# A change to a kernel

A Trainium2 kernel in raw Bass. Each change is traced through the code before it is run; then its result is given, and at the end why.

## The inputs

From the reference program:

~~~python
kernel_name = 'mk_xattn_ffn_d2_seqx_r8_2e4a65'
~~~

The reference program's inputs, by name, type and shape:

~~~text
x: float32 [16, 128, 128]
ctx_768: float32 [16, 128, 96]
L0_xattn_wq: float32 [128, 128]
L0_xattn_bq: float32 [128]
L0_xattn_wk: float32 [96, 128]
L0_xattn_bk: float32 [128]
L0_xattn_wv: float32 [96, 128]
L0_xattn_bv: float32 [128]
L0_xattn_wo: float32 [128, 128]
L0_xattn_bo: float32 [128]
L0_ffn_gate_w: float32 [8, 128]
L0_ffn_We: float32 [8, 128, 128]
L1_xattn_Wq: float32 [128, 1024]
L1_xattn_Wk: float32 [96, 1024]
L1_xattn_Wv: float32 [96, 1024]
L1_xattn_Wo: float32 [1024, 128]
L1_xattn_bo: float32 [128]
L1_xattn_q_down: float32 [128, 32]
L1_xattn_q_up: float32 [32, 1024]
L1_xattn_q_alpha: float32 [1]
L1_xattn_k_down: float32 [96, 32]
L1_xattn_k_up: float32 [32, 1024]
L1_xattn_k_alpha: float32 [1]
L1_xattn_v_down: float32 [96, 32]
L1_xattn_v_up: float32 [32, 1024]
L1_xattn_v_alpha: float32 [1]
L1_xattn_o_down: float32 [1024, 32]
L1_xattn_o_up: float32 [32, 128]
L1_xattn_o_alpha: float32 [1]
L1_xattn_Wk_ipa: float32 [96, 1024]
L1_xattn_Wv_ipa: float32 [96, 1024]
L1_ffn_router_w1: float32 [128, 128]
L1_ffn_router_w2: float32 [128, 16]
L1_ffn_w1: float32 [16, 128, 256]
L1_ffn_w2: float32 [16, 128, 256]
L1_ffn_w3: float32 [16, 256, 128]
~~~

## The kernel

This version passes the check below. Parts that the changes do not touch are left out, as marked.

~~~python
from contextlib import ExitStack
import concourse.bass as bass
from concourse import mybir
F32 = mybir.dt.float32
BF16 = mybir.dt.bfloat16
I32 = mybir.dt.int32
ALU = mybir.AluOpType
ACT = mybir.ActivationFunctionType
X = mybir.AxisListType.X
B, S, D = 16, 128, 128
C = 96
H = 16
D0 = D // H
D1 = 64
ID = H * D1
RANK = 32
IPA = 4
ORG = S - IPA
# ... lines 19 to 23 left out
CH = 4
NCH = H // CH
BANK = 512
def named(make, prefix, names):
    return type(prefix, (), {name: make(f"{prefix}_{name}") for name in names.split()})
def after(eng, sem, value):
    if not isinstance(value, int) or value >= 1:
        eng.wait_ge(sem, value)
# ... lines 32 to 47 left out
def build_program(nc, T, out):
    with ExitStack() as ctx:
        def sb(name, shape, dt=F32):
            return ctx.enter_context(nc.sbuf_tensor(name, shape, dt))
        def sem(name):
            return ctx.enter_context(nc.semaphore(name))
        bank = [ctx.enter_context(nc.psum_tensor(f"bank{n}", [128, BANK], F32)) for n in range(8)]
        MAXB = bank[0]
        SCB = bank[1:3]
        OB = bank[3:5]
        PB = bank[5:7]
        TB = bank[7]
        def blocks(b_, rows=128):
            return b_[0:rows, :].rearrange("p (g n) -> p g n", g=CH)
        ident = sb("ident", [128, 128])
        ident_bf = sb("ident_bf", [128, 128], BF16)
        pick = sb("pick", [128, H, 128], BF16)
# ... lines 65 to 72 left out
        class Arena:
            def __init__(self, name, size):
                self.tile, self.size = sb(name, [128, size]), size
                self.again()
            def again(self):
                self.at = 0
            def take(self, shape, dt=F32):
                rows, dims = shape[0], shape[1:]
                n = 1
                for d in dims:
                    n *= d
                words = n if dt in (F32, I32) else n // 2
                assert self.at + words <= self.size, (self.at + words, self.size)
                flat = self.tile[0:rows, self.at:self.at + words]
                self.at += words
                if dt != F32:
                    flat = flat.bitcast(dt)
# ... lines 90 to 105 stand in the diff
        o0T = sb("o0T", [64, 2, 2, 128])
        rsum0 = sb("rsum0", [64, 2, 2, 128])
        hmask = sb("hmask", [128, H])
        v1 = late.take([128, 2, H, D1 + 1])
        negmax = sb("negmax", [128, 128], BF16)
        negmaxT = sb("negmaxT", [128, 2, 128], BF16)
        pT = sb("pT", [128, 2, CH, 128])
        rsum = sb("rsum", [128, 2, H])
        o = sb("o", [128, 2, ID])
        oT = sb("oT", [128, 2, 8, 128])
        wq0 = early.take([D, D])
        wk0 = early.take([C, D])
        bq0 = sb("bq0", [128, 1])
# ... lines 119 to 125 left out
        we = early.take([D, E0, D])
# ... lines 127 to 131 left out
        negtop = sb("negtop", [128, 2, 1])
        ew = sb("ew", [128, 2, E0])
        wsum = sb("wsum", [128, 2, 1])
        ffn_w = sb("ffn_w", [128, 2, E0])
        ys = early.take([128, 2, E0, D])
# ... lines 137 to 142 stand in the diff
        alpha = sb("alpha", [128, 4])
        ipa_k = late.take([D, B, H * IPA])
        ipa_v = sb("ipa_v", [H * IPA, B, D])
        ipa_s = sb("ipa_s", [128, 2, H, IPA])
        ipa_max = sb("ipa_max", [128, 2, H])
        ipa_sum = sb("ipa_sum", [128, 2, H])
        ipa_pT = sb("ipa_pT", [H * IPA, 2, 128])
        early.again()
        wki = early.take([C, ID])
        wvi = early.take([C, ID])
        down = early.take([128, 3, RANK])
        down_o = early.take([128, 8, RANK])
        downT = early.take([RANK, 3 + 8, 128])
        up = early.take([RANK, 3, ID])
        up_o = early.take([RANK, D])
        ctx_ipa = early.take([B * IPA, C])
        ctx_ipaT = early.take([C, B * IPA])
# ... lines 160 to 165 stand in the diff
        rw2 = early.take([D, E1])
        rw2_wide = early.take([D, 8 * (D + E1)])
        ew1 = early.take([D, 2, F1])
        ew2 = early.take([D, 2, F1])
        ew3 = early.take([128, 2, F1 // 128, D])
        count_i = early.take([128, 128], I32)
        count = early.take([128, 128])
        eo_all = early.take([128, B, EG, D])
        xn_all = early.take([128, B, D])
        late.again()
        xgT = late.take([D, B, E1, CAP])
        hs = late.take([128, 2, 2, 512])
        late_mark = late.at
# ... lines 179 to 185 stand in the diff
        ex_max = sb("ex_max", [128, 2, 1])
        ex_sum = sb("ex_sum", [128, 2, 1])
        top = sb("top", [128, 2, CAP])
        top_at = sb("top_at", [128, 2, CAP], mybir.dt.uint32)
        top_at_f = sb("top_at_f", [128, 2, CAP])
        slot_at = sb("slot_at", [128, B, EG])
        slot_w = sb("slot_w", [128, B, EG])
        ipa_v_dram = nc.dram_tensor("ipa_v_scratch", (B, 2 * IPA, 8, D), F32, kind="Internal").ap()
        block = ctx.enter_context(nc.Block())
        made = named(sem, "made", "consts ident pick hmask vm")
        got = named(sem, "got", "x ctx attn0 ffn0 attn1 ipa route stored")
        ln = named(sem, "ln", "stats mv veps rstd")
        phase_end = sem("phase_end")
        A = named(sem, "a", "ctx_in xn tr xc_T qk qm km v q_sb k_sb v_sb q_bf k_bf smax maxed negT negT_sb "
# ... lines 200 to 207 stand in the diff
        G = named(sem, "g", "xn row turned oh got xg")
        X1 = named(sem, "x", "w0 w1 gv silu h eo eo_act eo_dve")
        w_in = (X1.w0, X1.w1)
        Y = named(sem, "y", "row sum x_new stored")
# ... lines 212 to 214 left out
        def act_exp(act, Z, keys, width, b, j):
            act.wait_ge(Z.score, b * NCH + j + 1)
            after(act, Z.pv, b * NCH + j - 1)
            act.activation(pT[0:keys, j % 2, :, :], blocks(SCB[j % 2], keys), ACT.Exp,
                           scale=float(width) ** -0.5).then_inc(Z.exp, 1)
        def dve_max(dve, Z, f, j, column, keys):
            dve.wait_ge(Z.smax, f * NCH + j + 1)
            after(dve, Z.negT, f)
            dve.tensor_reduce(negmax[:, column:column + CH], blocks(MAXB)[:, :, 0:keys], X, ALU.max,
                              negate=True).then_inc(Z.maxed, 1)
        def dve_negmaxT(dve, Z, f, uf, width):
            dve.wait_ge(Z.negT, f + 1)
            dve.tensor_copy(negmaxT[0:width, uf, :], TB[0:width, 0:128]).then_inc(Z.negT_sb, 1)
        def dve_xn(dve, Z, b, u):
            dve.tensor_scalar(xn[:, u, :], x_all[:, b, :], mv[:, b, 0:1], rstd[:, b, :],
                              ALU.subtract, ALU.mult).then_inc(Z.xn, 1)
# ... lines 231 to 235 left out
        def pe_transpose_in(pe, Z, to, f, uf, freed):
            pe.wait_ge(Z.xn, f + 1)
            pe.wait_ge(Z.ctx_in, f + 1)
            after(pe, Z.v_sb, freed)
            pe.transpose(to[:, 0:128], xn[:, uf, :], ident[:, :])
            pe.transpose(to[0:C, 128:256], ctx_in[:, uf, :], ident[:, :]).then_inc(Z.tr, 1)
        def act_transposed_in(act, Z, of, f, uf):
            act.wait_ge(Z.tr, f + 1)
            act.activation(xT[:, uf, :], of[:, 0:128], ACT.Copy).then_inc(Z.xc_T, 1)
            act.activation(cT[:, uf, :], of[0:C, 128:256], ACT.Copy).then_inc(Z.xc_T, 1)
        def pool_ctx(pool, Z, b, u):
            after(pool, Z.tr, b - 1)
            pool.tensor_copy(ctx_in[:, u, :], ctx_all[:, b, :]).then_inc(Z.ctx_in, 1)
        def experts(eng, first, body):
            first(0, 0, 0)
# ... lines 251 to 254 left out
                body(E1 - 4 + q, EG - 1, q)
        def rw2_of(b):
            return rw2_wide[:, 128 * (b % 8):128 * (b % 8) + 128]
        def eo_got(q, half, n):
# ... lines 259 to 268 stand in the diff
            sp.dma_start(ctx_all[:, :, :], T["ctx_768"].rearrange("b s c -> s b c")).then_inc(got.ctx, 16)
            sp.dma_start(wq0[:, :], T["L0_xattn_wq"]).then_inc(got.attn0, 16)
            sp.dma_start(wk0[:, :], T["L0_xattn_wk"]).then_inc(got.attn0, 16)
            for bias, name in ((bq0, "L0_xattn_bq"), (bk0, "L0_xattn_bk")):
                sp.dma_start(bias[:, :], T[name].rearrange("(p a) -> p a", a=1)).then_inc(got.attn0, 16)
            sp.dma_start(wv0[:, :], T["L0_xattn_wv"]).then_inc(got.attn0, 16)
            sp.dma_start(bv0[:, :], T["L0_xattn_bv"].rearrange("(a n) -> a n", a=1).broadcast_to((128, D))).then_inc(got.attn0, 16)
            sp.dma_start(wo0[:, :, :], T["L0_xattn_wo"].rearrange("(a p) n -> p a n", a=2)).then_inc(got.attn0, 16)
# ... lines 277 to 285 stand in the diff
                sp.dma_start(alpha[:, n:n + 1], T[f"L1_xattn_{name}_alpha"].rearrange("(a n) -> a n", a=1)
                             .broadcast_to((128, 1))).then_inc(got.attn1, 16)
            engines_meet(sp, 1)
# ... lines 289 to 302 stand in the diff
            sp.wait_ge(W.out, 16)
            for c in range(8):
                sp.dma_start(ipa_v[8 * c:8 * c + 8, :, :], ipa_v_dram[:, :, c, :].rearrange("b r n -> r b n"))\
                    .then_inc(W.back, 16)
            engines_meet(sp, 3)
            sp.dma_start(rw1[:, :], T["L1_ffn_router_w1"]).then_inc(got.route, 16)
            sp.dma_start(rw2[:, :], T["L1_ffn_router_w2"]).then_inc(got.route, 16)
            def expert_weights(e, q):
                for slot, w in ((ew1, "L1_ffn_w1"), (ew2, "L1_ffn_w2")):
                    sp.dma_start(slot[:, q % 2, :], T[w][e, :, :]).then_inc(w_in[q % 2], 16)
# ... lines 313 to 331 left out
        def _(pool):
            pool.memset(minus_half[:, :], -0.5).then_inc(made.consts, 1)
            pool.memset(ident[:, :], 0.0).then_inc(made.ident, 1)
            pool.memset(ident_bf[:, :], 0.0).then_inc(made.ident, 1)
            pool.memset(pick[:, :, :], 0.0).then_inc(made.pick, 1)
            pool.wait_ge(made.ident, 2)
            for m in (ident, ident_bf):
                pool.affine_select(out=m[:, :], in_=m[:, :], compare_op=ALU.not_equal, fill=1.0, base=0,
                                   pattern=[[-1, 128]], channel_multiplier=1).then_inc(made.ident, 1)
            pool.memset(ones_row[:, :], 1.0).then_inc(made.ident, 1)
            for j in range(2):
                pool.wait_ge(made.pick, j + 1)
                pool.affine_select(out=pick[:, :, :], in_=pick[:, :, :], compare_op=ALU.not_equal, fill=1.0,
                                   base=-64 * j, pattern=[[-1, H], [0, 128]], channel_multiplier=1)\
                    .then_inc(made.pick, 1)
            pool.memset(hmask[:, :], 1.0).then_inc(made.hmask, 1)
            for base, way in ((0, 1), (D0 - 1, -1)):
                pool.wait_ge(made.hmask, 1 if way == 1 else 2)
                pool.affine_select(out=hmask[:, :], in_=hmask[:, :], compare_op=ALU.is_ge, fill=0.0, base=base,
                                   pattern=[[-D0 * way, H]], channel_multiplier=way).then_inc(made.hmask, 1)
            pool.memset(negmax[:, :], 0.0).then_inc(made.consts, 1)
# ... lines 353 to 357 left out
            def body(b, u):
                f, uf = b + 1, 1 - u
# ... lines 360 to 373 left out
            pool.memset(ipa_kT[:, :, :, :, :], 0.0).then_inc(W.zeros, 1)
            pool.memset(ipa_vT[:, :, :, :, :], 0.0).then_inc(W.zeros, 1)
            pool.memset(v1[:, :, :, D1:D1 + 1], 1.0).then_inc(W.zeros, 1)
            pool.memset(negmax[:, :], 0.0).then_inc(W.zeros, 1)
# ... lines 378 to 384 left out
            pool.tensor_copy(rw2_wide[:, :].rearrange("p (b n) -> p b n", b=8)[:, :, 0:E1],
                             rw2[:, :].unsqueeze(1).broadcast_to((D, 8, E1))).then_inc(R.wide, 1)
            def body(b, u):
                f, uf = b + 1, 1 - u
# ... lines 389 to 399 left out
        def _(dve):
# ... lines 401 to 424 left out
                                  rsum0[:, ut, :, :], ALU.mult).then_inc(A.o, 1)
            def body(b, u):
                f, t, uo = b + 1, b - 1, 1 - u
                if there(t):
# ... lines 429 to 435 stand in the diff
                    dve.tensor_tensor(vm[:, uo, :, :, 0:D0],
                                      PB[1][:, 0:D].rearrange("p (a h d) -> p a h d", a=2, h=8),
                                      bv0[:, :].rearrange("p (a h d) -> p a h d", a=2, h=8), ALU.add)\
                        .then_inc(A.v_sb, 1)
                if there(t):
                    dve.wait_ge(A.proj, t + 1)
                    dve_residual(dve, A, t, TB[:, 0:D])
                if there(f):
                    dve_max(dve, A, f, 0, 0, S)
# ... lines 445 to 456 left out
            dve.tensor_copy(gateT[:, :], TB[:, 0:E0]).then_inc(F.gateT, 1)
# ... lines 458 to 461 left out
            def ffn0(b, u):
# ... lines 463 to 468 left out
                other = lg[:, u, :].unsqueeze(1).broadcast_to((128, E0, E0))
                step(2, dve.tensor_reduce(negtop[:, u, :], lg[:, u, :], X, ALU.max, negate=True))
                dve.tensor_tensor(beat[:, u, :, :], other, mine, ALU.is_gt).then_inc(F.step, 1)
# ... lines 472 to 497 left out
            with dve.Fori(0, B // 2 - 1) as i:
                body(i * 2, 0)
                body(i * 2 + 1, 1)
            body(B - 2, 0)
# ... lines 502 to 508 stand in the diff
            dve.tensor_copy(downT[:, 1:3, 0:C], blocks(PB[0], RANK)[:, 1:3, 0:C]).then_inc(W.downT, 1)
            for n in range(2):
                dve.tensor_copy(downT[:, 3 + 4 * n:7 + 4 * n, :], blocks(SCB[n], RANK)).then_inc(W.downT, 1)
            dve.wait_ge(W.alpha, 1)
            for n, (w, rows) in enumerate(((wq1, D), (wk1, C), (wv1, C))):
                for half in range(2):
                    part = w[:, 512 * half:512 * half + 512]
                    dve.wait_ge(W.prod, 2 * n + half + 1)
                    dve.scalar_tensor_tensor(part, bank[2 * n + half][0:rows, :], alpha[0:rows, n:n + 1], part,
                                             ALU.mult, ALU.add).then_inc(W.folded, 1)
            for half in range(2):
                part = wo1[:, 4 * half:4 * half + 4, :]
                dve.wait_ge(W.prod, 7 + half)
                dve.scalar_tensor_tensor(part, blocks(bank[6 + half]), alpha[:, 3:4], part,
                                         ALU.mult, ALU.add).then_inc(W.folded, 1)
            dve.wait_ge(W.ctxT_ps, 1)
            dve.tensor_copy(ctx_ipaT[:, :], bank[0][0:C, 0:B * IPA]).then_inc(W.ctxT, 1)
# ... lines 526 to 531 stand in the diff
                for two in range(2):
                    rows = slice(64 * two, 64 * two + 64)
                    dve.tensor_copy(to[rows, :, :, two, :], bank[3 + n][rows, :].rearrange(
# ... lines 535 to 545 stand in the diff
            engines_meet(dve, 3)
            dve.wait_ge(ln.rstd, 3)
            dve_xn(dve, Z, 0, 0)
            def norm(b, u, j):
                dve.wait_ge(Z.pv, b * NCH + j + 1)
                got_o = OB[j % 2][:, 0:CH * (D1 + 1)].rearrange("p (h d) -> p h d", h=CH)
                sums = rsum[:, u, CH * j:CH * j + CH]
                dve.reciprocal(sums, got_o[:, :, D1]).then_inc(Z.rsum, 1)
                dve.wait_ge(Z.rsum, b * NCH + j + 1)
                dve.tensor_tensor(o[:, u, CH * D1 * j:CH * D1 * (j + 1)].rearrange("p (h d) -> p h d", h=CH),
                                  got_o[:, :, 0:D1], sums.unsqueeze(2).broadcast_to((128, CH, D1)), ALU.mult)\
                    .then_inc(Z.o, 1)
            def ipa_scores(f, uf):
                dve.wait_ge(Z.ipa_score, f + 1)
                sc = TB[:, 0:H * IPA].rearrange("p (h j) -> p h j", h=H)
                dve.tensor_reduce(ipa_max[:, uf, :], sc, X, ALU.max).then_inc(Z.ipa_step, 1)
# ... lines 562 to 564 left out
            def ipa_norm(f, uf):
                dve.wait_ge(Z.ipa_exp, f + 1)
                dve.tensor_reduce(ipa_sum[:, uf, :], ipa_s[:, uf, :, :], X, ALU.add).then_inc(Z.ipa_step, 1)
                dve.wait_ge(Z.ipa_step, f * 3 + 2)
                dve.reciprocal(ipa_sum[:, uf, :], ipa_sum[:, uf, :]).then_inc(Z.ipa_step, 1)
                dve.wait_ge(Z.ipa_step, f * 3 + 3)
                dve.tensor_tensor(ipa_s[:, uf, :, :], ipa_s[:, uf, :, :],
                                  ipa_sum[:, uf, :].unsqueeze(2).broadcast_to((128, H, IPA)), ALU.mult)\
                    .then_inc(Z.ipa_p, 1)
            def body(b, u):
                f, t, uo = b + 1, b - 1, 1 - u
# ... lines 576 to 588 stand in the diff
                if there(f):
                    dve.wait_ge(Z.v0, f + 1)
                    dve.tensor_copy(v1[0:ORG, uo, 0:8, 0:D1], PB[0][0:ORG, :].rearrange("p (h d) -> p h d", h=8))\
                        .then_inc(Z.v0_sb, 1)
                if there(t):
# ... lines 594 to 598 left out
                if there(f):
                    dve_max(dve, Z, f, 0, 0, ORG)
                    dve_max(dve, Z, f, 1, CH, ORG)
                if there(b):
# ... lines 603 to 613 stand in the diff
            engines_meet(dve, 4)
            variances(Z.stats, 4)
            dve.wait_ge(ln.rstd, 4)
            for b in range(B):
                dve.tensor_scalar(xn_all[:, b, :], x_all[:, b, :], mv[:, b, 0:1], rstd[:, b, :],
                                  ALU.subtract, ALU.mult).then_inc(R.xn, 1)
# ... lines 620 to 643 left out
            for t in range(2):
                dve.wait_ge(R.turned, t + 1)
# ... lines 646 to 651 left out
            def body(b, u):
                after(dve, G.got, b - 1)
                dve.tensor_scalar(xn[:, u, :], x_all[:, b, :], mv[:, b, 0:1], rstd[:, b, :],
                                  ALU.subtract, ALU.mult).then_inc(G.xn, 1)
# ... lines 656 to 705 left out
        def _(act):
# ... lines 707 to 709 left out
            def body(b, u):
                f, uf = b + 1, 1 - u
                if there(f):
                    act_transposed_in(act, A, PB[1], f, uf)
                if there(b):
# ... lines 715 to 723 stand in the diff
                    act.wait_ge(A.k_sb, f + 1)
                    for h in range(H):
                        if h == 8 and there(b):
                            act_exp(act, A, S, D0, b, 1)
                        ins = act.activation(km_bf[:, uf, h, :], kT[:, uf, 0, :], ACT.Copy, scale=hmask[:, h:h + 1])
                        if h % CH == CH - 1:
# ... lines 730 to 737 left out
            def body(b, u):
                if there(b):
                    act.wait_ge(F.tr, b + 1)
                    act.activation(xT[:, u, :], (TB, MAXB)[u][:, 0:128], ACT.Copy).then_inc(F.xT, 1)
                t, ut = b - 1, 1 - u
                if there(t):
                    act.wait_ge(F.step, t * FSTEPS + 2)
                    act.activation(ew[:, ut, :], lg[:, ut, :], ACT.Exp, bias=negtop[:, ut, :]).then_inc(F.ex, 1)
# ... lines 746 to 755 left out
            body(B, 0)
            engines_meet(act, 2)
            engines_meet(act, 3)
            def body(b, u):
# ... lines 760 to 765 stand in the diff
                    for half, done in enumerate((Z.oTr0, Z.oTr1)):
                        act.wait_ge(done, t + 1)
                        act.activation(oT[:, uo, 4 * half:4 * half + 4, :], blocks(PB[half]), ACT.Copy)\
                            .then_inc(Z.oT_sb, 1)
# ... lines 770 to 785 stand in the diff
                    act.wait_ge(Z.v1, f + 1)
                    act.activation(v1[0:ORG, uo, 8:16, 0:D1], PB[1][0:ORG, :].rearrange("p (h d) -> p h d", h=8),
                                   ACT.Copy).then_inc(Z.v1_sb, 1)
                    act.wait_ge(Z.ipa_sub, f + 1)
                    act.activation(ipa_s[:, uo, :, :], ipa_s[:, uo, :, :], ACT.Exp, scale=D1 ** -0.5)\
                        .then_inc(Z.ipa_exp, 1)
                if there(b):
                    act_exp(act, Z, ORG, D1, b, 3)
# ... lines 794 to 796 left out
            for n in range(4):
                act.wait_ge(R.tr, n + 1)
                act.activation(xT4[:, n % 2, :, :], blocks(bank[n % 2]), ACT.Copy).then_inc(R.xT, 1)
                act.wait_ge(R.hid, n + 1)
                act.activation(hT4[:, n % 2, 0:4, :], blocks(bank[2 + n % 2]), ACT.Silu).then_inc(R.h, 1)
            for t in range(2):
                act.wait_ge(R.step, t * (4 + 11 + 5) + 1)
                act.activation(probs[:, t, :], bank[4 + t][:, 0:128], ACT.Exp, bias=ex_max[:, t, :]).then_inc(R.ex, 1)
            def body(b, u):
                act.wait_ge(G.turned, b + 1)
                after(act, G.got, b - 1)
                act.activation(oh[:, u, 0:4, :], blocks(bank[u]), ACT.Copy).then_inc(G.oh, 1)
# ... lines 809 to 831 left out
        def _(pe):
            pe.wait_ge(made.ident, 5)
            pe.wait_ge(made.pick, 3)
            pe.wait_ge(made.vm, 2)
            pe.wait_ge(got.attn0, 16 * 8)
# ... lines 837 to 843 stand in the diff
                    pe.wait_ge(A.negT_sb, b + 1)
                    pe.wait_ge(A.qm, b + 1)
                    pe.wait_ge(A.k_sb, b + 1)
                after(pe, A.exp, b * NCH + j - 1)
                for g in range(CH):
                    h = CH * j + g
                    to = blocks(SCB[j % 2])[:, g, :]
                    pe.matmul(to, pick[0:H, h, :], negmaxT[0:H, u, :], start=True, stop=False)
                    mm = pe.matmul(to, kT[:, u, 0, :], qm[:, u, h, :], start=False, stop=True)
# ... lines 853 to 865 left out
            def body(b, u):
# ... lines 867 to 871 left out
                if there(f):
                    pe.wait_ge(A.xc_T, 2 * f + 2)
                    after(pe, A.km, f * NCH)
                    pe.matmul(PB[0][:, 0:128], wq0[:, :], xT[:, uo, :], start=True, stop=True)
                    pe.matmul(PB[0][:, 128:256], wk0[:, :], cT[:, uo, :], start=True, stop=True).then_inc(A.qk, 1)
                    pe.matmul(PB[1][:, 0:D], cT[:, uo, :], wv0[:, :], start=True, stop=True).then_inc(A.v, 1)
                if there(b):
                    scores(b, u, 1)
                if there(t):
# ... lines 881 to 885 left out
                    pe.matmul(TB[:, 0:D], ones_row[:, :], bo0[:, :], start=False, stop=True).then_inc(A.proj, 1)
# ... lines 887 to 904 left out
                if there(f):
                    after(pe, A.x_new, f - 1)
                    pe.wait_ge(A.maxed, f * NCH + NCH)
                    pe.matmul(TB[0:H, 0:128], negmax[:, 0:H], ident_bf[:, :], start=True, stop=True)\
                        .then_inc(A.negT, 1)
# ... lines 910 to 914 left out
            pe.transpose(TB[:, 0:E0], gate_in[:, :], ident[0:E0, 0:E0]).then_inc(F.gate_tr, 1)
            pe.wait_ge(F.gateT, 1)
            def body(b, u):
                if there(b):
                    pe.wait_ge(F.xn, b + 1)
                    after(pe, F.xT, b - 1)
                    pe.transpose((TB, MAXB)[u][:, 0:128], xn[:, u, :], ident[:, :]).then_inc(F.tr, 1)
                t, ut = b - 1, 1 - u
                if there(t):
                    pe.wait_ge(F.xT, t + 1)
                    after(pe, F.ysum, t - 1)
                    pe.matmul(PB[ut][:, 0:E0], xT[:, ut, :], gateT[:, :], start=True, stop=True).then_inc(F.logit, 1)
                    for half in range(2):
                        mm = pe.matmul(blocks((SCB, OB)[ut][half]), xT[:, ut, :], we[:, 4 * half:4 * half + 4, :],
                                       start=True, stop=True)
                    mm.then_inc(F.y, 1)
            body(0, 0)
            body(1, 1)
            with pe.Fori(0, B // 2 - 1) as i:
                body(i * 2 + 2, 0)
# ... lines 935 to 941 stand in the diff
            for n in range(2):
                for c in range(4):
                    mm = pe.transpose(blocks(SCB[n], RANK)[:, c, :], down_o[:, 4 * n + c, :], ident[:, :])
                mm.then_inc(W.turned, 1)
            pe.wait_ge(W.downT, 3)
            for n, rows in enumerate((D, C, C)):
                for half in range(2):
                    pe.matmul(bank[2 * n + half][0:rows, :], downT[:, n, 0:rows], up[:, n, 512 * half:512 * half + 512],
                              start=True, stop=True).then_inc(W.prod, 1)
            for half in range(2):
                for c in range(4):
                    mm = pe.matmul(blocks(bank[6 + half])[:, c, :], downT[:, 3 + 4 * half + c, :], up_o[:, :],
                                   start=True, stop=True)
                mm.then_inc(W.prod, 1)
            pe.wait_ge(W.folded, 1)
            pe.transpose(bank[0][0:C, 0:B * IPA], ctx_ipa[:, :], ident[0:B * IPA, 0:B * IPA]).then_inc(W.ctxT_ps, 1)
            for n in range(2):
                pe.wait_ge(W.folded, 3)
                for c in range(4):
# ... lines 961 to 968 stand in the diff
                                   start=True, stop=True)
                mm.then_inc(W.kv_ps, 1)
            pe.wait_ge(W.wq1T, 2)
            pe.wait_ge(W.kT, 2)
            for n in range(2):
                for c in range(4):
                    mm = pe.matmul(blocks(bank[5 + n])[:, c, :], wq1T[:, 4 * n + c, :],
                                   ipa_kT[:, 4 * n + c, :, :, :], start=True, stop=True)
                mm.then_inc(W.prod, 1)
            pe.wait_ge(W.vT, 2)
            for n in range(2):
                for c in range(4):
                    mm = pe.matmul(blocks(bank[(7, 0)[n]])[:, c, :], ipa_vT[:, 4 * n + c, :, :, :],
# ... lines 982 to 1010 stand in the diff
                if j == 0:
                    pe.wait_ge(Z.v0_sb, b + 1)
                    pe.wait_ge(Z.v1_sb, b + 1)
                after(pe, Z.o, b * NCH + j - 1)
                for g in range(CH):
# ... lines 1016 to 1025 stand in the diff
                if there(f):
                    pe.wait_ge(Z.xn, f + 1)
                    pe.wait_ge(Z.ctx_in, f + 1)
                    after(pe, Z.negT_sb, f)
                    pe.transpose(TB[:, 0:128], xn[:, uo, :], ident[:, :])
                    pe.transpose(TB[0:C, 128:256], ctx_in[:, uo, :], ident[:, :]).then_inc(Z.tr, 1)
                if there(b):
                    scores(b, u, 0)
                if there(t):
                    pe.wait_ge(Z.o, t * NCH + NCH)
                    pe.wait_ge(Z.v0_sb, t + 2) if there(b) else None
                    pe.wait_ge(Z.v1_sb, t + 2) if there(b) else None
                    for half, done in enumerate((Z.oTr0, Z.oTr1)):
                        for c in range(4):
                            n = 4 * half + c
                            mm = pe.transpose(blocks(PB[half])[:, c, :], o[:, uo, 128 * n:128 * n + 128], ident[:, :])
                        mm.then_inc(done, 1)
                if there(b):
                    scores(b, u, 1)
                if there(f):
# ... lines 1046 to 1058 stand in the diff
                        pe.wait_ge(Z.xc_T, 2 * f + 2)
                    for c in range(8):
                        pe.matmul(TB[:, 0:D], oT[:, uo, c, :], wo1[:, c, :], start=(c == 0), stop=False)
                    if isinstance(t, int) and t == 0:
                        pe.wait_ge(W.back, 16 * 8)
                    pe.matmul(TB[:, 0:D], ipa_pT[:, uo, :], ipa_v[:, t, :], start=False, stop=False)
                    pe.matmul(TB[:, 0:D], ones_row[:, :], bo1[:, :], start=False, stop=True).then_inc(Z.proj, 1)
# ... lines 1066 to 1072 stand in the diff
                    after(pe, Z.x_new, f - 1)
                    pe.matmul(TB[:, 0:H * IPA], xT[:, uo, :], ipa_k[:, f, :], start=True, stop=True)\
                        .then_inc(Z.ipa_score, 1)
                if there(b):
                    values(b, u, 1)
# ... lines 1078 to 1085 left out
                if there(f):
                    maxima(f, uo, 2)
                    pe.wait_ge(Z.ipa_p, f + 1)
                    pe.matmul(TB[0:H * IPA, 0:128], ipa_s[:, uo, :, :].rearrange("p h j -> p (h j)"), ident[:, :],
                              start=True, stop=True).then_inc(Z.ipa_turn, 1)
                    maxima(f, uo, 3)
                if there(b):
                    values(b, u, 3)
# ... lines 1094 to 1100 stand in the diff
            for n in range(4):
                pe.wait_ge(R.xn, 4 * n + 4)
                after(pe, R.xT, n - 1)
                for k in range(4):
                    mm = pe.transpose(blocks(bank[n % 2])[:, k, :], xn_all[:, 4 * n + k, :], ident[:, :])
                mm.then_inc(R.tr, 1)
                pe.wait_ge(R.xT, n + 1)
                after(pe, R.h, n - 1)
                pe.matmul(bank[2 + n % 2][:, :], rw1[:, :], xT4[:, n % 2, :, :], start=True, stop=True).then_inc(R.hid, 1)
# ... lines 1110 to 1117 left out
            for t in range(2):
# ... lines 1119 to 1123 left out
                mm.then_inc(R.turned, 1)
            def body(b, u):
# ... lines 1126 to 1129 left out
                mm.then_inc(G.turned, 1)
                pe.wait_ge(G.oh, b + 1)
                after(pe, G.xg, b - 1)
                pe.matmul(bank[2 + u][:, :], xn[:, u, :], oh[:, u, 0:4, :], start=True, stop=True).then_inc(G.got, 1)
# ... lines 1134 to 1186 left out
~~~

## The check

Each version is built for the chip and then run in the instruction-level simulator with its race detector on. The run must end, and the outputs must be finite and agree with the reference within bounds. A version can fail by a data race, a semaphore race, a deadlock, NaN or inf, wrong values, a read of memory that it has not written, or a refusal by the build. The simulator fills memory that was never written with NaN and refuses most reads of bytes that still belong to an earlier tile. The race detector takes semaphore waits and drains, with what follows from them, as order. Queue order serves between TensorE's matmuls and transposes, except in the row-tile case below; on another engine it does not order a compute instruction's write after an earlier compute instruction's read, whatever the distance. It also counts as data races, when nothing orders them, two engines on one PSUM bank and 32-partition quadrant, reads included; two matmuls from different row tiles of one tiling mode into one bank and quadrant; and two Pool instructions in which different Q7 cores both read or both write the same 16 partitions, the cores being counted from each operand's start partition. A wait on an engine's compute instruction covers its earlier compute instructions. Most reads of SBUF or PSUM bytes last written under another tensor's name are refused, padding included.

## Change 1, to the kernel above

~~~diff
--- before.py
+++ after.py
@@ -90,16 +90,17 @@
                 letters = "abcde"[:len(dims)]
                 return flat.rearrange(f"p ({' '.join(letters)}) -> p {' '.join(letters)}",
                                       **dict(zip(letters, dims)))
-        early = Arena("early", 15360)
+        early = Arena("early", 15872)
         late = Arena("late", 11776)
         ctx_in = sb("ctx_in", [128, 2, C])
         xn = sb("xn", [128, 2, D])
         xT = sb("xT", [128, 2, 128])
         cT = sb("cT", [C, 2, 128])
-        qT = sb("qT", [128, 2, 8, 128])
-        kT = sb("kT", [128, 2, 8, 128])
-        q_bf = late.take([128, 2, 8, 128], BF16)
-        k_bf = late.take([128, 2, 8, 128], BF16)
+        qT = sb("qT", [128, 2, 128])
+        q_bf = sb("q_bf", [128, 2, 128], BF16)
+        kT = sb("kT", [128, 2, H, ORG + IPA])
+        x_bf = sb("x_bf", [128, 2, 128], BF16)
+        k_bf = late.take([128, 2, H, 128], BF16)
         qm = early.take([128, 2, H, 128])
         km_bf = early.take([128, 2, H, 128], BF16)
         vm = early.take([128, 2, 2, 8, 136])
@@ -137,6 +138,7 @@
         ysum = sb("ysum", [128, 2, D])
         wq1 = late.take([D, ID])
         wk1 = late.take([C, ID])
+        mT = late.take([C, H, D])
         wv1 = late.take([C, ID])
         wo1 = late.take([128, 8, D])
         bo1 = sb("bo1", [1, D])
@@ -160,6 +162,7 @@
         ipa_kT = early.take([128, 8, B, 2, IPA])
         ipa_vT = early.take([128, 8, B, 2, IPA])
         wq1T = early.take([128, 8, D])
+        wk1T = early.take([128, 8, C])
         ipa_v_rows = early.take([128, 8, D])
         early.again()
         rw1 = early.take([D, D])
@@ -179,7 +182,7 @@
         oh_bf = late.take([128, 2, EG, 128], BF16)
         late.at = late_mark
         sg = late.take([128, 2, 512])
-        xT4, hT4 = pT, qT
+        xT4, hT4 = pT, oT
         oh = kT
         ohw = oT
         probs = sb("probs", [128, 2, 128])
@@ -200,8 +203,8 @@
                             "score exp pv rsum o oTr oT_sb proj x_new stats")
         F = named(sem, "f", "gate_tr gateT lower xn tr xT logit y step ex w ysum ys0 x_new stats")
         FSTEPS = 11
-        W = named(sem, "w", "turned downT alpha folded wq1T_ps wq1T ctxT_ps ctxT kv_ps kT vT zeros prod ipa_k ipa_v_rows out back")
-        Z = named(sem, "z", "ctx_in xn tr xc_T q0 q1 k0 k1 v0 v1 q0_sb q1_sb k0_sb k1_sb v0_sb v1_sb q_bf k_bf "
+        W = named(sem, "w", "wk1T_ps wk1T mT_ps mT turned downT alpha folded wq1T_ps wq1T ctxT_ps ctxT kv_ps kT vT zeros prod ipa_k ipa_v_rows out back")
+        Z = named(sem, "z", "ctx_in xn tr xc_T x_bf k0 k1 k2 k3 v0 v1 k0_sb k1_sb k2_sb k3_sb v0_sb v1_sb k_bf "
                             "smax maxed negT negT_sb score exp pv rsum o oTr0 oTr1 oT_sb proj x_new stats "
                             "ipa_score ipa_step ipa_sub ipa_exp ipa_p ipa_turn ipa_pT")
         R = named(sem, "r", "wide count xn tr xT hid h logit step ex turned slot")
@@ -259,10 +262,6 @@
             return bank[4 + 2 * (q % 2) + half][32 * n:32 * n + 32, 0:2 * D].rearrange("p (k d) -> p k d", k=2)
         def eo_rows(g, q, half, n):
             return eo_all[32 * q:32 * q + 32, :, :, :].rearrange("p (h k n) g d -> p h n g k d", h=2, k=2)[:, half, n, g, :, :]
-        def by_pair(sp, to, w, done):
-            for two in range(2):
-                sp.dma_start(to[:, :].rearrange("k (c t m) -> k t c m", c=8, t=2)[:, two, :, :],
-                             w[:, 512 * two:512 * two + 512].rearrange("k (c m) -> k c m", c=8)).then_inc(done, 16)
         @block.sync
         def _(sp):
             sp.dma_start(x_all[:, :, :], T["x"].rearrange("b s d -> s b d")).then_inc(got.x, 16)
@@ -277,9 +276,8 @@
             sp.dma_start(bo0[:, :], T["L0_xattn_bo"].rearrange("(a n) -> a n", a=1)).then_inc(got.attn0, 16)
             sp.dma_start(gate_in[:, :], T["L0_ffn_gate_w"]).then_inc(got.ffn0, 16)
             sp.dma_start(we[:, :, :], T["L0_ffn_We"].rearrange("e d m -> d e m")).then_inc(got.ffn0, 16)
-            by_pair(sp, wq1, T["L1_xattn_Wq"], got.attn1)
-            by_pair(sp, wk1, T["L1_xattn_Wk"], got.attn1)
-            sp.dma_start(wv1[:, :], T["L1_xattn_Wv"]).then_inc(got.attn1, 16)
+            for w, name in ((wq1, "Wq"), (wk1, "Wk"), (wv1, "Wv")):
+                sp.dma_start(w[:, :], T["L1_xattn_" + name]).then_inc(got.attn1, 16)
             sp.dma_start(wo1[:, :, :], T["L1_xattn_Wo"].rearrange("(c p) n -> p c n", p=128)).then_inc(got.attn1, 16)
             sp.dma_start(bo1[:, :], T["L1_xattn_bo"].rearrange("(a n) -> a n", a=1)).then_inc(got.attn1, 16)
             for n, name in enumerate("qkvo"):
@@ -289,14 +287,11 @@
             engines_meet(sp, 2)
             for n, (name, rows) in enumerate((("q", D), ("k", C), ("v", C))):
                 sp.dma_start(down[0:rows, n, :], T[f"L1_xattn_{name}_down"]).then_inc(got.attn1, 16)
-                if name == "v":
-                    sp.dma_start(up[:, n, :], T[f"L1_xattn_{name}_up"]).then_inc(got.attn1, 16)
-                else:
-                    by_pair(sp, up[:, n, :], T[f"L1_xattn_{name}_up"], got.attn1)
+                sp.dma_start(up[:, n, :], T[f"L1_xattn_{name}_up"]).then_inc(got.attn1, 16)
             sp.dma_start(down_o[:, :, :], T["L1_xattn_o_down"].rearrange("(c p) r -> p c r", p=128)).then_inc(got.attn1, 16)
             sp.dma_start(up_o[:, :], T["L1_xattn_o_up"]).then_inc(got.attn1, 16)
             sp.dma_start(ctx_ipa[:, :], T["ctx_768"][:, ORG:S, :].rearrange("b j c -> b j c")).then_inc(got.attn1, 16)
-            by_pair(sp, wki, T["L1_xattn_Wk_ipa"], got.attn1)
+            sp.dma_start(wki[:, :], T["L1_xattn_Wk_ipa"]).then_inc(got.attn1, 16)
             sp.dma_start(wvi[:, :], T["L1_xattn_Wv_ipa"]).then_inc(got.attn1, 16)
             sp.wait_ge(W.ipa_v_rows, 2)
             sp.dma_start(ipa_v_dram.rearrange("b r c n -> (b r) c n"), ipa_v_rows[:, :, :]).then_inc(W.out, 16)
@@ -429,7 +424,7 @@
                     norm(t, uo)
                 if there(f):
                     dve.wait_ge(A.q_sb, f + 1)
-                    dve.tensor_tensor(qm[:, uo, :, :], qT[:, uo, 0:1, :].broadcast_to((128, H, 128)),
+                    dve.tensor_tensor(qm[:, uo, :, :], qT[:, uo, :].unsqueeze(1).broadcast_to((128, H, 128)),
                                       hmask[:, :].unsqueeze(2).broadcast_to((128, H, 128)), ALU.mult)\
                         .then_inc(A.qm, 1)
                     dve.wait_ge(A.v, f + 1)
@@ -502,7 +497,7 @@
             body(B - 1, 1)
             engines_meet(dve, 2)
             variances(F.stats, 3)
-            dve.wait_ge(got.attn1, 16 * 25)
+            dve.wait_ge(got.attn1, 16 * 20)
             dve.tensor_scalar(alpha[:, :], alpha[:, :], 1.0 / RANK, None, ALU.mult).then_inc(W.alpha, 1)
             dve.wait_ge(W.turned, 3)
             dve.tensor_copy(downT[:, 0, :], PB[0][0:RANK, 0:128])
@@ -526,6 +521,14 @@
             for n in range(2):
                 dve.wait_ge(W.wq1T_ps, n + 1)
                 dve.tensor_copy(wq1T[:, 4 * n:4 * n + 4, :], blocks(bank[1 + n])).then_inc(W.wq1T, 1)
+            for n in range(2):
+                dve.wait_ge(W.wk1T_ps, n + 1)
+                dve.tensor_copy(wk1T[:, 4 * n:4 * n + 4, :], bank[1 + n][:, 0:4 * C].rearrange("p (c k) -> p c k", c=4))\
+                    .then_inc(W.wk1T, 1)
+            for n in range(4):
+                dve.wait_ge(W.mT_ps, n + 1)
+                dve.tensor_copy(mT[:, :, :].rearrange("c (n g t) d -> c n t g d", n=2, t=2)[:, n // 2, n % 2, :, :],
+                                blocks(bank[6 + n % 2], C)).then_inc(W.mT, 1)
             dve.wait_ge(W.zeros, 4)
             for n, (to, done) in enumerate(((ipa_kT, W.kT), (ipa_vT, W.vT))):
                 dve.wait_ge(W.kv_ps, n + 1)
@@ -535,11 +538,8 @@
                         "p (c b j) -> p c b j", c=8, b=B)).then_inc(done, 1)
             for n in range(2):
                 dve.wait_ge(W.prod, 9 + n)
-                for two in range(2):
-                    first = IPA * (8 * two + 4 * n)
-                    dve.tensor_copy(ipa_k[:, :, first:first + 4 * IPA].rearrange("p b (c j) -> p c b j", c=4),
-                                    bank[5 + n][:, :].rearrange("p (c b t j) -> p t c b j", c=4, b=B, t=2)
-                                    [:, two, :, :, :]).then_inc(W.ipa_k, 1)
+                dve.tensor_copy(ipa_k[:, :, 32 * n:32 * n + 32].rearrange("p b (c r) -> p c b r", c=4),
+                                bank[5 + n][:, :].rearrange("p (c b r) -> p c b r", c=4, b=B)).then_inc(W.ipa_k, 1)
             for n in range(2):
                 dve.wait_ge(W.prod, 11 + n)
                 dve.tensor_copy(ipa_v_rows[:, 4 * n:4 * n + 4, :], blocks(bank[(7, 0)[n]])).then_inc(W.ipa_v_rows, 1)
@@ -576,13 +576,13 @@
                 if there(t):
                     norm(t, uo, 3)
                 if there(f):
-                    dve.wait_ge(Z.q0, f + 1)
-                    dve.tensor_copy(qT[:, uo, 0:4, :], blocks(PB[0])).then_inc(Z.q0_sb, 1)
+                    dve.wait_ge(Z.k0, f + 1)
+                    dve.tensor_copy(kT[:, uo, 0:4, 0:ORG], blocks(PB[0])[:, :, 0:ORG]).then_inc(Z.k0_sb, 1)
                 if there(b):
                     norm(b, u, 0)
                 if there(f):
-                    dve.wait_ge(Z.k0, f + 1)
-                    dve.tensor_copy(kT[:, uo, 0:4, :], blocks(PB[0])).then_inc(Z.k0_sb, 1)
+                    dve.wait_ge(Z.k2, f + 1)
+                    dve.tensor_copy(kT[:, uo, 8:12, 0:ORG], blocks(PB[0])[:, :, 0:ORG]).then_inc(Z.k2_sb, 1)
                 if there(t):
                     dve.wait_ge(Z.proj, t + 1)
                     dve_residual(dve, Z, t, TB[:, 0:D])
@@ -603,11 +603,11 @@
                     norm(b, u, 2)
                 if there(f):
                     ipa_norm(f, uo)
-                    dve_max(dve, Z, f, 2, 64, ORG)
+                    dve_max(dve, Z, f, 2, 2 * CH, ORG)
                     dve.wait_ge(Z.ipa_turn, f + 1)
                     dve.tensor_copy(ipa_pT[:, uo, :], TB[0:H * IPA, 0:128]).then_inc(Z.ipa_pT, 1)
-                    dve_max(dve, Z, f, 3, 64 + CH, ORG)
-                    dve_negmaxT(dve, Z, f, uo, 128)
+                    dve_max(dve, Z, f, 3, 3 * CH, ORG)
+                    dve_negmaxT(dve, Z, f, uo, H)
                 if there(b + 2):
                     dve_xn(dve, Z, b + 2, u)
             pipelined(dve, body)
@@ -715,9 +715,9 @@
                     act_exp(act, A, S, D0, b, 0)
                 if there(f):
                     act.wait_ge(A.qk, f + 1)
-                    act.activation(qT[:, uf, 0, :], PB[0][:, 0:128], ACT.Identity, bias=bq0[:, :])\
+                    act.activation(qT[:, uf, :], PB[0][:, 0:128], ACT.Identity, bias=bq0[:, :])\
                         .then_inc(A.q_sb, 1)
-                    act.activation(q_bf[:, uf, 0, :], PB[0][:, 0:128], ACT.Identity, bias=bq0[:, :])\
+                    act.activation(q_bf[:, uf, :], PB[0][:, 0:128], ACT.Identity, bias=bq0[:, :])\
                         .then_inc(A.q_bf, 1)
                     act.activation(kT[:, uf, 0, :], PB[0][:, 128:256], ACT.Identity, bias=bk0[:, :])\
                         .then_inc(A.k_sb, 1)
@@ -760,6 +760,8 @@
                 f, t, uo = b + 1, b - 1, 1 - u
                 if there(f):
                     act_transposed_in(act, Z, TB, f, uo)
+                    act.wait_ge(Z.xc_T, 2 * f + 1)
+                    act.activation(x_bf[:, uo, :], xT[:, uo, :], ACT.Copy).then_inc(Z.x_bf, 1)
                 if there(b):
                     act_exp(act, Z, ORG, D1, b, 0)
                 if there(t):
@@ -770,16 +772,15 @@
                 if there(b):
                     act_exp(act, Z, ORG, D1, b, 1)
                 if there(f):
-                    act.wait_ge(Z.q1, f + 1)
-                    act.activation(qT[:, uo, 4:8, :], blocks(PB[1]), ACT.Copy).then_inc(Z.q1_sb, 1)
-                    act.wait_ge(Z.k1, f + 1)
-                    act.activation(kT[:, uo, 4:8, :], blocks(PB[1]), ACT.Copy).then_inc(Z.k1_sb, 1)
-                    for full, low, first, second, done in ((qT, q_bf, Z.q0_sb, Z.q1_sb, Z.q_bf),
-                                                           (kT, k_bf, Z.k0_sb, Z.k1_sb, Z.k_bf)):
-                        act.wait_ge(first, f + 1)
-                        act.wait_ge(second, f + 1)
+                    for n, (done, copied, other) in enumerate(((Z.k1, Z.k1_sb, Z.k0_sb), (Z.k3, Z.k3_sb, Z.k2_sb))):
+                        act.wait_ge(done, f + 1)
+                        act.activation(kT[:, uo, 8 * n + 4:8 * n + 8, 0:ORG], blocks(PB[1])[:, :, 0:ORG], ACT.Copy)\
+                            .then_inc(copied, 1)
+                        act.wait_ge(other, f + 1)
+                        act.wait_ge(copied, f + 1)
                         after(act, Z.smax, (f - 1) * NCH)
-                        act.activation(low[:, uo, :, :], full[:, uo, :, :], ACT.Copy).then_inc(done, 1)
+                        act.activation(k_bf[:, uo, 8 * n:8 * n + 8, 0:ORG], kT[:, uo, 8 * n:8 * n + 8, 0:ORG], ACT.Copy)\
+                            .then_inc(Z.k_bf, 1)
                 if there(b):
                     act_exp(act, Z, ORG, D1, b, 2)
                 if there(f):
@@ -837,7 +838,7 @@
             def maxima(f, uf, j):
                 pe.wait_ge(A.km, f * NCH + j + 1)
                 after(pe, A.maxed, f * NCH + j)
-                pe.matmul(blocks(MAXB), q_bf[:, uf, 0, :], km_bf[:, uf, CH * j:CH * j + CH, :],
+                pe.matmul(blocks(MAXB), q_bf[:, uf, :], km_bf[:, uf, CH * j:CH * j + CH, :],
                           start=True, stop=True).then_inc(A.smax, 1)
             def scores(b, u, j):
                 if j == 0:
@@ -935,7 +936,7 @@
                 body(i * 2 + 3, 1)
             body(B, 0)
             engines_meet(pe, 2)
-            pe.wait_ge(got.attn1, 16 * 25)
+            pe.wait_ge(got.attn1, 16 * 20)
             for n, rows in enumerate((D, C, C)):
                 mm = pe.transpose(PB[0][0:RANK, 128 * n:128 * n + rows], down[0:rows, n, :], ident[0:rows, 0:rows])
             mm.then_inc(W.turned, 1)
@@ -961,8 +962,24 @@
                     mm = pe.transpose(blocks(bank[1 + n])[:, c, :], wq1[:, 128 * (4 * n + c):128 * (4 * n + c + 1)],
                                       ident[:, :])
                 mm.then_inc(W.wq1T_ps, 1)
+            for n in range(2):
+                pe.wait_ge(W.wq1T, n + 1)
+                for c in range(4):
+                    mm = pe.transpose(bank[1 + n][:, C * c:C * c + C], wk1[:, 128 * (4 * n + c):128 * (4 * n + c + 1)],
+                                      ident[0:C, 0:C])
+                mm.then_inc(W.wk1T_ps, 1)
+            pe.wait_ge(W.wk1T, 2)
+            pe.wait_ge(W.folded, 8)
+            for n in range(4):
+                after(pe, W.mT, n - 1)
+                rows = slice(D1 * (n % 2), D1 * (n % 2) + D1)
+                for g in range(CH):
+                    c = CH * (n // 2) + g
+                    mm = pe.matmul(blocks(bank[6 + n % 2], C)[:, g, :], wk1T[rows, c, :], wq1T[rows, c, :],
+                                   start=True, stop=True)
+                mm.then_inc(W.mT_ps, 1)
+            pe.wait_ge(W.mT, 4)
             pe.wait_ge(W.ctxT, 1)
-            pe.wait_ge(W.folded, 8)
             for n, w in enumerate((wki, wvi)):
                 for c in range(8):
                     mm = pe.matmul(bank[3 + n][:, 64 * c:64 * c + 64], w[:, 128 * c:128 * c + 128], ctx_ipaT[:, :],
@@ -982,29 +999,23 @@
                                    wo1[:, 4 * n + c, :], start=True, stop=True)
                 mm.then_inc(W.prod, 1)
             engines_meet(pe, 3)
-            def place(j):
-                return slice(D1 * (j // 2), D1 * (j // 2) + D1), CH * (j % 2)
             def maxima(f, uf, j):
-                rows, c0 = place(j)
-                pe.wait_ge(Z.q_bf, f + 1)
-                pe.wait_ge(Z.k_bf, f + 1)
+                if j == 0:
+                    pe.wait_ge(Z.x_bf, f + 1)
+                pe.wait_ge(Z.k_bf, 2 * f + 1 + j // 2)
                 after(pe, Z.maxed, f * NCH + j)
-                for g in range(CH):
-                    mm = pe.matmul(blocks(MAXB)[:, g, 0:ORG], q_bf[rows, uf, c0 + g, :], k_bf[rows, uf, c0 + g, 0:ORG],
-                                   start=True, stop=True)
-                mm.then_inc(Z.smax, 1)
+                pe.matmul(blocks(MAXB)[:, :, 0:ORG], x_bf[:, uf, :], k_bf[:, uf, CH * j:CH * j + CH, 0:ORG],
+                          start=True, stop=True).then_inc(Z.smax, 1)
             def scores(b, u, j):
-                rows, c0 = place(j)
                 if j == 0:
-                    for s in (Z.negT_sb, Z.q0_sb, Z.q1_sb, Z.k0_sb, Z.k1_sb):
+                    for s in (Z.negT_sb, Z.k0_sb, Z.k1_sb, Z.k2_sb, Z.k3_sb):
                         pe.wait_ge(s, b + 1)
                 after(pe, Z.exp, b * NCH + j - 1)
                 for g in range(CH):
-                    c = c0 + g
+                    h = CH * j + g
                     to = blocks(SCB[j % 2], ORG)[:, g, :]
-                    pe.matmul(to, pick[rows.start:rows.start + 8, c, 0:ORG], negmaxT[rows.start:rows.start + 8, u, :],
-                              start=True, stop=False)
-                    mm = pe.matmul(to, kT[rows, u, c, 0:ORG], qT[rows, u, c, :], start=False, stop=True)
+                    pe.matmul(to, pick[0:H, h, 0:ORG], negmaxT[0:H, u, :], start=True, stop=False)
+                    mm = pe.matmul(to, kT[:, u, h, 0:ORG], xT[:, u, :], start=False, stop=True)
                 mm.then_inc(Z.score, 1)
             def values(b, u, j):
                 pe.wait_ge(Z.exp, b * NCH + j + 1)
@@ -1016,10 +1027,11 @@
                     mm = pe.matmul(OB[j % 2][:, (D1 + 1) * g:(D1 + 1) * (g + 1)], pT[0:ORG, j % 2, g, :],
                                    v1[0:ORG, u, CH * j + g, :], start=True, stop=True)
                 mm.then_inc(Z.pv, 1)
-            def into(n, uf, w, src, done, freed_by, f):
+            def keys(n, uf, f, done, freed_by):
                 after(pe, *freed_by)
-                for c in range(4):
-                    mm = pe.matmul(blocks(PB[n])[:, c, :], w[:, 128 * (4 * n + c):128 * (4 * n + c + 1)], src[:, uf, :], start=True, stop=True)
+                for g in range(CH):
+                    mm = pe.matmul(blocks(PB[n % 2])[:, g, 0:ORG], mT[:, CH * n + g, :], cT[:, uf, 0:ORG],
+                                   start=True, stop=True)
                 mm.then_inc(done, 1)
             def body(b, u):
                 f, t, uo = b + 1, b - 1, 1 - u
@@ -1046,13 +1058,13 @@
                     pe.wait_ge(Z.xc_T, 2 * f + 2)
                     if there(t):
                         pe.wait_ge(Z.oT_sb, 2 * t + 2)
-                    into(0, uo, wq1, xT, Z.q0, (Z.v0_sb, f), f)
-                    into(1, uo, wq1, xT, Z.q1, (Z.v1_sb, f), f)
+                    keys(0, uo, f, Z.k0, (Z.v0_sb, f))
+                    keys(1, uo, f, Z.k1, (Z.v1_sb, f))
                 if there(b):
                     values(b, u, 0)
                 if there(f):
-                    into(0, uo, wk1, cT, Z.k0, (Z.q0_sb, f + 1), f)
-                    into(1, uo, wk1, cT, Z.k1, (Z.q1_sb, f + 1), f)
+                    keys(2, uo, f, Z.k2, (Z.k0_sb, f + 1))
+                    keys(3, uo, f, Z.k3, (Z.k1_sb, f + 1))
                 if there(t):
                     pe.wait_ge(Z.oT_sb, 2 * t + 2)
                     if there(f):
@@ -1066,7 +1078,7 @@
                 if there(b):
                     scores(b, u, 2)
                 if there(f):
-                    for n, (done, freed) in enumerate(((Z.v0, Z.k0_sb), (Z.v1, Z.k1_sb))):
+                    for n, (done, freed) in enumerate(((Z.v0, Z.k2_sb), (Z.v1, Z.k3_sb))):
                         pe.wait_ge(freed, f + 1)
                         pe.matmul(PB[n][0:ORG, :], cT[:, uo, 0:ORG], wv1[:, 512 * n:512 * n + 512],
                                   start=True, stop=True).then_inc(done, 1)
@@ -1094,7 +1106,7 @@
                 if there(f):
                     pe.wait_ge(Z.maxed, f * NCH + NCH)
                     pe.wait_ge(Z.ipa_pT, f + 1)
-                    pe.matmul(TB[:, 0:128], negmax[:, :], ident_bf[:, :], start=True, stop=True).then_inc(Z.negT, 1)
+                    pe.matmul(TB[0:H, 0:128], negmax[:, 0:H], ident_bf[:, :], start=True, stop=True).then_inc(Z.negT, 1)
             pipelined(pe, body)
             engines_meet(pe, 4)
             pe.wait_ge(R.wide, 2)
~~~

### Trace

1. Hunks, in order.
   - Arenas: `early` grows to 15872 words. `qT` becomes [128,2,128], `q_bf` its own tensor, `kT` [128,2,16,128], new `x_bf`, and `k_bf` [128,2,16,128] in `late`.
   - New `mT` (late) and `wk1T` (early). `hT4` now aliases `oT`.
   - Semaphores: W gains four names. Z swaps the q names for `x_bf` and `k2`/`k3`.
   - sync: `by_pair` goes, weights load in natural order, and `got.attn1` is awaited at 20 instead of 25.
   - VectorE: A reads the new `qT`; `wk1T` and `mT` copies; `ipa_k` in one copy per bank; `kT` copies after `k0`/`k2`; max columns 8 and 12; `negmaxT` width H.
   - ScalarE: `x_bf`; `kT` halves from PB[1]; `k_bf` in two halves.
   - TensorE: transposes of `wk1`, products into banks 6 and 7, then new `maxima`, `scores`, `keys`, freed-by names and `negT`.

2. Space. The printed `late` takes are k_bf 2048, v1 2080, wq1 1024, wk1 1024, mT 2048, wv1 1024, wo1 1024 and ipa_k 1024, or 11296 words against 11776. The earlier q_bf and k_bf pair also took 2048. Unprinted lines between these takes could take more `late`; the printed ones fit.
   Phase-2 `early`: 1024+1024+96+256+1408+3072+128+96+64+1024+1024+1024+768+1024 = 12032, under 15872.
   Whole SBUF per partition: qT −7168, kT +8192, q_bf +512, x_bf +512, early +2048, or +4096 bytes net. The tensors come to roughly 190 KiB of about 208 KiB usable, which is not a near miss.

3. DMA count. Phase 0 issues wq1, wk1, wv1, wo1, bo1 (5) and four alphas: 9. Phase 2 issues 3 down, 3 up, down_o, up_o, ctx_ipa, wki and wvi: 11. The total is 20, equal to `16 * 20` on both waiting engines.

4. Does head order still agree? Column 128c+64t+m is now head 2c+t. The product for n uses `rows` of t=n%2 and c=4(n//2)+g, so head 8(n//2)+2g+t. The view `"c (n g t) d -> c n t g d"` selects the same head. For `ipa_k`, `to[rows, :, :, two, :]` puts t in the column (b,t,j), and column 32n+8c+(4t+j) equals 4(2(4n+c)+t)+j. wv1 and wo1 were natural already, and values use `CH * j + g`. The orders match.

5. Algebra. `mT` for a head is the [96,128] product of wk1T [64,96] and wq1T [64,128], contracted over the 64 head dims. `keys` contracts C: lhsT [96,128], rhs cT [96,124], giving [128,124]. `scores` contracts D with `xT`. That is x·Wq·Wkᵀ·ctxᵀ. Both weights carry their alpha fold, and the exp scale still uses D1. Nothing printed gives this layer a q or k bias.

6. Setup on the banks. The `wk1` transpose into bank 1+n waits `pe.wait_ge(W.wq1T, n + 1)`, so bank 1 is free. VectorE finished all eight folds before that copy, so `wk1` is final. Its in [96,128], identity [96,96], out [128,96] agree.
   Are there two row tiles in one bank? n=0 (rows 0-63) writes bank 6, n=1 (rows 64-127) bank 7, n=2 (rows 0-63) bank 6, n=3 bank 7. Each bank sees one row tile here, and n=2, 3 also wait W.mT 1, 2. Banks 6 and 7 held wo1 products, which `pe.wait_ge(W.folded, 8)` shows read (6+2 increments). Later 128-row products into 6 and 7 come after `pe.wait_ge(W.mT, 4)`.

7. Is there a cycle in setup? VectorE order: folds, ctxT, wq1T, wk1T, mT, kv copies. TensorE order: products, ctxT_ps, wq1T_ps, wk1T_ps, mT_ps, kv. Each wait names an earlier step of the other side. W.ipa_k now reaches 2 instead of 4; no printed line waits on it, and `engines_meet(dve, 3)` follows.

8. Main loop, trip b=-1 (f=0). `keys(0)` and `keys(1)` skip their freed-by (value 0). VectorE copies kT heads 0-3 after k0≥1, ScalarE 4-7 after k1≥1. `keys(2)` waits k0_sb≥1 and `keys(3)` k1_sb≥1. ScalarE's first `k_bf` half waits k0_sb and k1_sb, the second k2_sb and k3_sb. Count per f is two: j=0,1 wait 2f+1 and j=2,3 wait 2f+2, matching 1 and 2 here.

9. Middle trip b=5 (f=6, t=4). PB[0] passes from v0 of sample 5 to oT transposes (wait v0_sb t+2=6), to keys(0) (wait oT_sb 2t+2=10 and v0_sb 6), to keys(2) (k0_sb 7), to v0 (k2_sb 7). PB[1] does the same with k1 and k3. Each reader precedes the next writer, so no two engines meet there.
   Deadlock: VectorE copies k0, then `norm(b,0)` needs pv 21. TensorE issues `values(b,0)` after keys(0), keys(1), needing exp 21, which ScalarE does before waiting on k1. ScalarE's wait on k3 needs keys(3), issued after `values(b,0)` and k1_sb. ScalarE has passed exp 22 by then, so scores 2 also runs. No loop closes.

10. Longer lives. `scores` now reads `xT[:, u, :]` until late in the trip. Could sample f's write into slot uo hit sample t's reads? `act.wait_ge(Z.tr, f + 1)` follows a transpose queued after the scores of t, and a wait on an engine's compute instruction covers its earlier compute ones. That line covers `x_bf` too, read by maxima of f-2. First reads: scores of b follow the earlier xc_T wait 2f+2 for that sample, and maxima j=0 waits x_bf f+1.
    `kT[:, uo, ...]`: VectorE waits k0, queued after the scores of t and after maxima that waited for `k_bf`, so ScalarE's read of the old kT is also ordered. `k_bf` has the smax wait (f-1)·4 as well.

11. Uninitialised bytes. kT and k_bf write 0:ORG only, and every phase-3 reader takes 0:ORG. MAXB columns 124-127 are outside `[:, :, 0:keys]`. negmax columns 0, 4, 8, 12 fill 0:H, `negT` writes TB[0:H], and the copy takes width H=16. `pick[0:H, h]` is one at partition h (base 0), as layer 0 uses. Operand pairs are bf16 with bf16 and fp32 with fp32; the free size is 496, within one bank. In each group `start=True` clears bits of only finished neighbours.

12. `hT4` and `ohw` are now both `oT`. hT4 is read by TensorE for logits, and ohw's first write is in an unprinted line. TensorE transposes for `R.turned` after the logits, and VectorE waits `R.turned`, so a writer in that chain is ordered; the exact line is left out. The last attention read of oT lies before `engines_meet(pe, 4)`.

13. Last trips. With b=15 there is no f, so no keys or maxima; scores wait on sample 15's k0..k3_sb ≥16, all supplied. With b=16 only t=15 remains.

14. Weighing. No fault follows from the printed lines. The riskiest new access is ScalarE's write of `xT` and `x_bf` while TensorE reads the prior tenant, closed by `act.wait_ge(Z.tr, f + 1)`. Remaining doubt lies in unprinted `late` takes and the oT alias. The forecast is a pass.

Verdict before the run: it passes the check (chance of passing: 85 in 100).

### Result

The version passed the check.

## Why change 1 passed

A near version failed with a data race:

~~~text
PsumBankConflict: PSUM bank conflict (core 0): PE WRITE(bank6) and the earlier PE WRITE(bank6) both use PSUM bank 6, partitions 0-31, and nothing orders them: the earlier instruction is PE instruction #1084 and engine PE is only synchronized with PE instructions through #1083. PSUM collision: two Tensor Engine matmuls from different row tiles (stationary operands at SBUF partitions 0 and 64, tiling mode 64x128) write the same PSUM bank quadrant (partitions 0-95 and 0-95) without ordering. The PE array runs different row tiles of one tiling mode concurrently; on trn2 this is NRT error 1004 (PSUM_COLLISION) at 4 or more fp32 columns per matmul and silently wrong sums at 1-2 columns.
[cut]
~~~

From that version to this one:

~~~diff
--- before.py
+++ after.py
@@ -528,5 +528,6 @@
             for n in range(4):
                 dve.wait_ge(W.mT_ps, n + 1)
-                dve.tensor_copy(mT[:, 4 * n:4 * n + 4, :], blocks(bank[6 + n % 2], C)).then_inc(W.mT, 1)
+                dve.tensor_copy(mT[:, :, :].rearrange("c (n g t) d -> c n t g d", n=2, t=2)[:, n // 2, n % 2, :, :],
+                                blocks(bank[6 + n % 2], C)).then_inc(W.mT, 1)
             dve.wait_ge(W.zeros, 4)
             for n, (to, done) in enumerate(((ipa_kT, W.kT), (ipa_vT, W.vT))):
@@ -972,8 +973,8 @@
             for n in range(4):
                 after(pe, W.mT, n - 1)
+                rows = slice(D1 * (n % 2), D1 * (n % 2) + D1)
                 for g in range(CH):
-                    h = CH * n + g
-                    rows = slice(D1 * (h % 2), D1 * (h % 2) + D1)
-                    mm = pe.matmul(blocks(bank[6 + n % 2], C)[:, g, :], wk1T[rows, h // 2, :], wq1T[rows, h // 2, :],
+                    c = CH * (n // 2) + g
+                    mm = pe.matmul(blocks(bank[6 + n % 2], C)[:, g, :], wk1T[rows, c, :], wq1T[rows, c, :],
                                    start=True, stop=True)
                 mm.then_inc(W.mT_ps, 1)
~~~

The near version broke in the `mT` setup. `wk1T` and `wq1T` hold two heads per 128-row block, so each product contracts 64 rows, from SBUF partition 0 or 64.

The deciding rule comes from the message, and the PSUM page states it too: matmuls from different row tiles of one tiling mode must not write one bank and quadrant without ordering. Queue order does not serve there.

In the near version `h = CH * n + g` and `rows` follows `h % 2`, so the four products of each n alternate between partitions 0 and 64 inside the one bank `bank[6 + n % 2]`, with no wait between them. The message says just that: bank 6, "partitions 0 and 64, tiling mode 64x128", PE synchronized only through #1083. The pair is likely g=0 and g=1 of n=0.

Here `rows = slice(D1 * (n % 2), D1 * (n % 2) + D1)` is fixed per n: n=0 and n=2 take rows 0-63 into bank 6, n=1 and n=3 rows 64-127 into bank 7. A bank therefore sees one row tile, and `after(pe, W.mT, n - 1)` holds its reuse until VectorE has copied it.

The products then come in another head order. The view `"c (n g t) d -> c n t g d"` stores each at head 8(n//2)+2g+n%2, matching `c = CH * (n // 2) + g`. The chip was not run.

The trace in hindsight. The forecast was right. Step 6 decided it: it asked about two row tiles in one bank, listed the four n with their rows and banks, and found one tile per bank. Step 4 checked the head order that this grouping requires. 

Step 14 named the `xT` and `x_bf` rewrite as the riskiest access; the near run shows the `mT` products were a real risk, already closed in step 6. Step 2's whole-SBUF figure and its unseen `late` takes, and step 12's `oT` alias, rested on left-out lines. The pass settles, for the simulator, that the arenas fit and that the alias brings no reported race or wrong value.

To carry over. When a change adds matmuls that contract 64 rows from partition 0 or 64, list row tile against PSUM bank for each one: TensorE queue order does not order different row tiles of one tiling mode writing the same bank and quadrant. If the products are regrouped for this, recheck where the copy stores each head.
